# A change to a kernel

A Trainium2 kernel in raw Bass. Each change is traced through the code before it is run; then its result is given, and at the end why.

## The inputs

From the reference program:

~~~python
kernel_name = 'mk_xattn_ffn_d1_seqx_r8_0a059a'
~~~

The reference program's inputs, by name, type and shape:

~~~text
x: float32 [4, 256, 256]
ctx_1024: float32 [4, 256, 128]
L0_xattn_in_proj_w: float32 [256, 128]
L0_xattn_conv_w: float32 [256, 4]
L0_xattn_conv_b: float32 [256]
L0_xattn_x_proj_w: float32 [40, 256]
L0_xattn_dt_proj_w: float32 [256, 8]
L0_xattn_dt_proj_b: float32 [256]
L0_xattn_A_log: float32 [256, 16]
L0_xattn_D: float32 [256]
L0_ffn_Wg: float32 [256, 8]
L0_ffn_w1: float32 [8, 256, 1024]
L0_ffn_w2: float32 [8, 1024, 256]
~~~

## The kernel

This version passes the check below. Parts that the changes do not touch are left out, as marked.

~~~python
from contextlib import ExitStack
import numpy as np
import concourse.bass as bass
from concourse import mybir
F32 = mybir.dt.float32
F32R = mybir.dt.float32r
BF16 = mybir.dt.bfloat16
U32 = mybir.dt.uint32
ALU = mybir.AluOpType
ACT = mybir.ActivationFunctionType
AX = mybir.AxisListType
P = 128
B, L, DM = 4, 256, 256
DC = 128
DI, DS, TAPS, DR = 256, 16, 4, 8
EC = DI // P
T = B * L
TILES = T // P
HALVES = 2
HT = T // HALVES
HTILES = HT // P
HB = B // HALVES
NE, TOPK, DFF = 8, 2, 1024
CAP = (5 * T * TOPK // NE + 3) // 4
SLOTS = NE * CAP
ET = (CAP + P - 1) // P
EROWS = [min(P, CAP - t * P) for t in range(ET)]
FC = DFF // P
KC = DM // P
ROW = DM + 2
NROWS = T * TOPK
DROPPED = 8192.0
EPS = 1e-5
CB, DTB, DSK, ALOG, NCH = 0, 1, 2, 3, 3 + DS
CID, CTRI, CDST = 0, P, 2 * P
CIOTA = CDST + TILES * TOPK
NCONST = CIOTA + NE
BC = 2 * DS
XPC = 3 * BC + DR
WP = 4
FP = FC // WP
RING = 4
SUMS = 2
AHEAD = RING + 1
PROJ, DELTA, TURN, LOGIT, COUNT = 1, 3, 2, 4, 9
def halves(hb):
    return slice(hb * HT, (hb + 1) * HT)
def build(nc, x, ctx_t, inproj_t, xproj_t, dtproj_t, conv_w, chan, wg, w1, w2, consts, sel, out):
    xe_dram = nc.dram_tensor("expert_rows", [SLOTS, ROW], F32, kind="Internal").ap()
    res_dram = nc.dram_tensor("result_rows", [NROWS, DM], F32, kind="Internal").ap()
    last_dram = nc.dram_tensor("last_rows", [T, DM], F32, kind="Internal").ap()
    with ExitStack() as ctx:
        def alloc(stack, name, shape, dt=F32):
            return stack.enter_context(nc.sbuf_tensor(name, shape, dt))
        def sb(name, shape, dt=F32):
            return alloc(ctx, name, shape, dt)
# ... lines 57 to 63 left out
        w1hi = sb("w1hi", [P, KC, DFF], F32R)
# ... lines 65 to 97 left out
        def sm(name, shape, dt=F32):
            return alloc(scan_mem, name, shape, dt)
        xnat = sm("xnat", [P, TILES, DM])
        zst = sm("zst", [P, TILES, DM])
# ... lines 102 to 109 left out
        delta = sm("delta", [P, EC, T])
        du = sm("du", [P, EC, T])
# ... lines 112 to 115 left out
        bsb = [sm(f"bsb{i}", [P, HT]) for i in range(RING)]
        dbu = [sm(f"dbu{i}", [P, EC, HT]) for i in range(RING)]
# ... lines 118 to 138 left out
        ps = ctx.enter_context(nc.psum_tensor("ps", [P, 8, HT], F32))
        y = ps[:, 0:2, :].rearrange("p b (t e) -> p (b t) e", e=DI)
        WORK, CBANK, BBANK = 2, 4, 6
        PBANK, DBANK = [BBANK, WORK], [WORK, WORK + 1, WORK + 1, WORK]
        s = {n: ctx.enter_context(nc.semaphore(n)) for n in (
            "ctx_in0 ctx_in1 inp_in x_in small_in sel_in w1_in w2_in xe_in fill_made xe_filled res_filled "
            "z_stats z_rstd z_scale zs_done zt_psum zt_done wg_psum wg_done "
            "cw_in ch_in cw_done conv_psum u_done xp_psum dtlo_done hi_done stack_done "
            "dt_psum sp_abs sp_exp sp_relu sp_sum sp_ln delta_done du_done a_exp a_done "
            "b_psum b_done c_psum da_done scan_done dbu_done mult_done ysum_done "
            "y_half y_used x1_done ln_var ln_rstd ln_scale xn_done xt_psum xt_done lg_psum lg_done top_sub top_exp "
            "multi_done pos_psum pos_done gates_done slots_done scattered "
            "w1hi_done w1lo_done w2hi_done w2lo_done xet_psum xthi_done xtlo_done meta_done "
            "h_psum hthi_done htlo_done o_psum o_done r_psum r_act r_dve res_out "
            "res_in last_in0 last_in1 last_in2 last_in3 last_out last_dst part_done sum_done out_done dve_step").split()}
        block = ctx.enter_context(nc.Block())
        @block.sync
        def _(sp):
            sp.dma_start(inps[:], inproj_t).then_inc(s["inp_in"], 16)
            for hb in range(HALVES):
                sp.dma_start(ctxs[:, halves(hb)], ctx_t[:, halves(hb)]).then_inc(s[f"ctx_in{hb}"], 16)
            sp.dma_start(xnat[:], x).then_inc(s["x_in"], 16)
            sp.dma_start(cst[:], consts).then_inc(s["small_in"], 16)
            sp.dma_start(dtps[3 * BC:3 * BC + DR, :], dtproj_t).then_inc(s["small_in"], 16)
            sp.dma_start(wgs[:], wg).then_inc(s["small_in"], 16)
            sp.dma_start(sels[:], sel).then_inc(s["sel_in"], 16)
            sp.wait_ge(s["fill_made"], 1)
            sp.dma_start(xe_dram.rearrange("(t p) r -> p t r", p=P),
# ... lines 167 to 175 left out
            def rows_in(e):
                sp.dma_start(xe[:, 0:2, :], xe_dram[e * CAP:e * CAP + 2 * P].rearrange("(t p) r -> p t r", p=P)).then_inc(s["xe_in"], 16)
                sp.dma_start(xe[0:EROWS[2], 2, :], xe_dram[e * CAP + 2 * P:(e + 1) * CAP]).then_inc(s["xe_in"], 16)
# ... lines 179 to 205 left out
        def _(pool):
            nc.gpsimd.memset(onesf[:], 1.0)
            nc.gpsimd.memset(ones[:], 1.0)
            nc.gpsimd.memset(nhalf[:], -0.5)
            nc.gpsimd.memset(fill[:, 0:DM + 1], 0.0)
            nc.gpsimd.memset(fill[:, DM + 1:ROW], DROPPED).then_inc(s["fill_made"], 1)
            pool.sem_inc(s["dbu_done"], RING)
            pool.wait_ge(s["z_stats"], 1)
            pool.wait_ge(s["fill_made"], 1)
            nc.gpsimd.tensor_tensor(rz[:], vz[:], nhalf[:], ALU.pow).then_inc(s["z_rstd"], 1)
            def max_plus_exp(hb):
                for c in range(EC):
                    pool.wait_ge(s["sp_relu"], hb * EC + c + 1)
                    pool.wait_ge(s["sp_exp"], hb * EC + c + 1)
                    nc.gpsimd.tensor_tensor(spr[hb][:, c, :], spr[hb][:, c, :], spe[hb][:, c, :], ALU.add
                                            ).then_inc(s["sp_sum"], 1)
            def delta_u(hb):
                for c in range(EC):
                    pool.wait_ge(s["delta_done"], EC * hb + c + 1)
                    nc.gpsimd.tensor_tensor(du[:, c, halves(hb)], delta[:, c, halves(hb)],
                                            u[:, c, halves(hb)], ALU.mult).then_inc(s["du_done"], 1)
            def step(hb, g, r):
                pool.wait_ge(s["b_done"], g + 1)
                pool.wait_ge(s["scan_done"], g + 1)
                nc.gpsimd.tensor_tensor(dbu[r][:], du[:, :, halves(hb)],
                                        bsb[r][:, None, :].to_broadcast([P, EC, HT]), ALU.mult
                                        ).then_inc(s["dbu_done"], 1)
            def steps(hb, lo, hi):
                with pool.Fori(lo, hi) as i:
                    for r in range(RING):
                        step(hb, RING * i + r, r)
            def row_rstd(hb):
                tiles = slice(hb * HTILES, (hb + 1) * HTILES)
                pool.wait_ge(s["ln_var"], hb + 1)
                nc.gpsimd.tensor_tensor(rx[:, tiles], vx[:, tiles], nhalf[:, tiles], ALU.pow
                                        ).then_inc(s["ln_rstd"], 1)
            def send(hb):
                pool.wait_ge(s["gates_done"], hb + 1)
                pool.wait_ge(s["slots_done"], hb + 1)
                for j in range(hb * HTILES, (hb + 1) * HTILES):
                    pool.wait_ge(s["xn_done"], j + 1)
                    for k in range(TOPK):
                        nc.gpsimd.indirect_dma_start(
                            xe_dram, bass.IndirectOffsetOnAxis(ap=sloti[:, j, k:k + 1], axis=0),
                            xrow[:, j, k, :], None, bounds_check=SLOTS - 1, oob_is_err=False
                        ).then_inc(s["scattered"], 16)
            max_plus_exp(0)
            delta_u(0)
            pool.wait_ge(s["du_done"], EC)
            steps(0, 0, 2)
            max_plus_exp(1)
            steps(0, 2, 3)
            delta_u(1)
            steps(0, 3, 4)
            pool.wait_ge(s["du_done"], EC * HALVES)
            steps(1, 4, 6)
            row_rstd(0)
            steps(1, 6, 8)
            pool.wait_ge(s["xe_filled"], 16)
            send(0)
            row_rstd(1)
            send(1)
            pool.wait_ge(s["res_filled"], 32)
            def send_results(e):
                last = e == NE - 1
                for t in range(ET):
                    if t < 2:
                        pool.wait_ge(s["r_act"], 2 * e + t + 1)
                    else:
                        pool.wait_ge(s["r_dve"], e + 1)
                    rows = lastd[0:EROWS[t], t, :] if last else dst[0:EROWS[t], e * ET + t, :]
                    if last and t == 0:
# ... lines 278 to 282 left out
            for e in range(NE):
                pool.wait_ge(s["w2_in"], 16 * (e + 1))
                for m in range(WP):
                    fs = slice(m * FP, (m + 1) * FP)
                    pool.wait_ge(s["w2hi_done"], WP * e + m + 1)
                    nc.gpsimd.tensor_tensor(w2lo[:, fs, :], w2raw[:, fs, :], w2hi[:, fs, :].bitcast(F32),
                                            ALU.subtract).then_inc(s["w2lo_done"], 1)
# ... lines 290 to 293 left out
        def _(act):
            act.dma_start(cwb[:], conv_w[None, :, :].to_broadcast([P, TAPS, DI])).then_inc(s["cw_in"], 16)
            act.dma_start(ch[:], chan).then_inc(s["ch_in"], 16)
            act.dma_start(xps[:], xproj_t).then_inc(s["small_in"], 16)
            def conv_silu(hb):
                for c in range(EC):
                    act.wait_ge(s["conv_psum"], hb * EC + c + 1)
                    nc.scalar.activation(u[:, c, halves(hb)], ps[:, 2 + hb * EC + c, :], ACT.Silu,
                                         bias=ch[:, c, CB:CB + 1]).then_inc(s["u_done"], 1)
            def parts(hb):
                act.wait_ge(s["xp_psum"], hb + 1)
                nc.scalar.activation(dtlo[3 * BC:3 * BC + DR, halves(hb)],
                                     ps[3 * BC:3 * BC + DR, PBANK[hb], :], ACT.Copy
                                     ).then_inc(s["dtlo_done"], 1)
                if hb:
                    act.wait_ge(s["stack_done"], hb)
                nc.scalar.activation(rest[:], ps[0:3 * BC, PBANK[hb], :], ACT.Copy)
                nc.scalar.activation(stack[:, halves(hb)], ps[0:3 * BC, PBANK[hb], :], ACT.Copy
                                     ).then_inc(s["hi_done"], 1)
            def z_silu(tiles):
                for j in tiles:
                    ins = nc.scalar.activation(zs[:, j, :], xnat[:, j, :], ACT.Silu,
                                               bias=nmz[:, j:j + 1], scale=rz[:, j:j + 1])
                ins.then_inc(s["zs_done"], 1)
            def exps(hb, c):
                q = hb * EC + c
                v = ps[:, DBANK[q], :]
                act.wait_ge(s["dt_psum"], q + 1)
                nc.scalar.activation(spe[hb][:, c, :], v, ACT.Abs, bias=ch[:, c, DTB:DTB + 1]
                                     ).then_inc(s["sp_abs"], 1)
                nc.scalar.activation(spr[hb][:, c, :], v, ACT.Relu, bias=ch[:, c, DTB:DTB + 1]
                                     ).then_inc(s["sp_relu"], 1)
                act.wait_ge(s["sp_abs"], q + 1)
                nc.scalar.activation(spe[hb][:, c, :], spe[hb][:, c, :], ACT.Exp, scale=-1.0
                                     ).then_inc(s["sp_exp"], 1)
            def logs(hb):
                for c in range(EC):
                    act.wait_ge(s["sp_exp"], hb * EC + c + 1)
                    nc.scalar.activation(spl[hb][:, c, :], spe[hb][:, c, :], ACT.Ln, bias=1.0
                                         ).then_inc(s["sp_ln"], 1)
            act.wait_ge(s["ch_in"], 16)
            conv_silu(0)
            act.wait_ge(s["z_scale"], 1)
            z_silu(range(0, 4))
            parts(0)
            z_silu(range(4, 8))
            nc.scalar.activation(anegs[:], ch[:, :, ALOG:ALOG + DS], ACT.Exp).then_inc(s["a_exp"], 1)
            for c in range(EC):
                exps(0, c)
            logs(0)
            conv_silu(1)
            def b_copy(g):
                act.wait_ge(s["b_psum"], g + 1)
                act.wait_ge(s["dbu_done"], g + 1)
                nc.scalar.activation(bsb[g % RING][:], ps[:, BBANK + g % SUMS, :], ACT.Copy
                                     ).then_inc(s["b_done"], 1)
            def decay(g):
                hb, n = g // DS, g % DS
                act.wait_ge(s["scan_done"], g + 1)
                for c in range(EC):
                    if n == 0:
                        act.wait_ge(s["delta_done"], EC * hb + c + 1)
                    nc.scalar.activation(
                        da[g % RING][:, c, :].rearrange("p (b l) -> p b l", b=HB)[:, :, 1:L],
                        delta[:, c, halves(hb)].rearrange("p (b l) -> p b l", b=HB)[:, :, 1:L],
                        ACT.Exp, scale=anegs[:, c, n:n + 1]).then_inc(s["da_done"], 1)
            def x1_turned(hb, m):
                act.wait_ge(s["xt_psum"], 2 * hb + m + 1)
                nc.scalar.activation(xnt[:, :, m * 2 * P:(m + 1) * 2 * P],
                                     ps[:, WORK + m, :].rearrange("p (c t) -> p c t", c=KC),
                                     ACT.Copy).then_inc(s["xt_done"], 1)
            def logits_out(hb, m):
                act.wait_ge(s["lg_psum"], 2 * hb + m + 1)
                nc.scalar.activation(lg[:, hb * HTILES + 2 * m:hb * HTILES + 2 * m + 2, :],
                                     ps[:, WORK + m, 0:2 * NE].rearrange("p (t e) -> p t e", e=NE),
                                     ACT.Copy).then_inc(s["lg_done"], 1)
            def counts_out(hb):
                act.wait_ge(s["pos_psum"], hb + 1)
                nc.scalar.activation(cum[:], ps[:, WORK, 0:HTILES * NE].rearrange("p (t e) -> p t e", e=NE),
                                     ACT.Copy).then_inc(s["pos_done"], 1)
# ... lines 374 to 378 left out
            def top_exp(hb):
                act.wait_ge(s["top_sub"], hb + 1)
                tiles = slice(hb * HTILES, (hb + 1) * HTILES)
                nc.scalar.activation(etop[:, tiles, :], etop[:, tiles, :], ACT.Exp).then_inc(s["top_exp"], 1)
            act.wait_ge(s["a_done"], 2)
            for g in range(HALVES * DS):
                if g == 0:
                    b_copy(0)
                decay(g)
                if g + 1 < HALVES * DS:
                    b_copy(g + 1)
                n = g - RING
                if n == PROJ:
                    parts(1)
                if n in (DELTA, DELTA + 1):
                    exps(1, n - DELTA)
                if n == DELTA + 1:
                    logs(1)
                n -= DS
                if n in (TURN, TURN + 1):
                    x1_turned(0, n - TURN)
                if n in (LOGIT, LOGIT + 1):
                    logits_out(0, n - LOGIT)
                if n == COUNT:
                    counts_out(0)
# ... lines 404 to 423 left out
            def split_w2(e, m):
                fs = slice(m * FP, (m + 1) * FP)
                act.wait_ge(s["w2_in"], 16 * (e + 1))
                act.wait_ge(s["o_psum"], e)
                nc.scalar.activation(w2hi[:, fs, :], w2raw[:, fs, :], ACT.Copy).then_inc(s["w2hi_done"], 1)
            def rows_hi(e):
                act.wait_ge(s["xet_psum"], e + 1)
                nc.scalar.activation(xthi[:, :, bass.ds(e * CAP, CAP)], ps[:, 6:8, 0:CAP], ACT.Copy
                                     ).then_inc(s["xthi_done"], 1)
            def hidden_hi(e, f):
                act.wait_ge(s["h_psum"], e * FC + f + 1)
                nc.scalar.activation(hthi[:, f, :], ps[:, f % 4, 0:CAP], ACT.Relu).then_inc(s["hthi_done"], 1)
            def gated_rows(e):
                act.wait_ge(s["r_psum"], e + 1)
                act.wait_ge(s["res_out"], 16 * ET * e)
                for t in range(2):
                    nc.scalar.activation(eo[:, t, :], ps[:, 6, t * DM:(t + 1) * DM], ACT.Copy,
                                         scale=gates[:, bass.ds(e * ET + t, 1), 0]).then_inc(s["r_act"], 1)
            def expert(e, first, last):
                for f in range(FC):
                    hidden_hi(e, f)
                    if f < WP:
                        split_w2(e, f)
                    if f == FC // 2 + 1 and not first:
                        gated_rows(e - 1)
                if not last:
                    rows_hi(e + 1)
                    for m in range(WP):
                        split_w1(e + 1, m)
                act.wait_ge(s["o_psum"], e + 1)
                nc.scalar.activation(eot[:], ps[:, 4:6, 0:CAP], ACT.Copy).then_inc(s["o_done"], 1)
            for m in range(WP):
                split_w1(0, m)
# ... lines 457 to 462 left out
        @block.tensor
        def _(pe):
            pe.sem_inc(s["ysum_done"], SUMS)
            pe.wait_ge(s["fill_made"], 1)
            for _ in range(11):
                nc.tensor.matmul(ps[:, BBANK + 1, 0:P], onesf[:], onesf[:], start=True, stop=True)
            def conv(hb):
                for c in range(EC):
                    acc = ps[:, 2 + hb * EC + c, :].rearrange("p (b l) -> p b l", b=HB)
                    src = ctxs[:, halves(hb)].rearrange("p (b l) -> p b l", b=HB)
                    for k in range(TAPS):
                        ins = nc.tensor.matmul(acc[:, :, k:L], cwb[:, TAPS - 1 - k, c * P:(c + 1) * P],
                                               src[:, :, 0:L - k], start=(k == 0), stop=(k == TAPS - 1),
                                               skip_group_check=True)
                    ins.then_inc(s["conv_psum"], 1)
            def x_proj(hb):
                pe.wait_ge(s["u_done"], EC * (hb + 1))
                for c in range(EC):
                    ins = nc.tensor.matmul(ps[0:XPC, PBANK[hb], :], xps[:, c, :], u[:, c, halves(hb)],
                                           start=(c == 0), stop=(c == EC - 1))
                ins.then_inc(s["xp_psum"], 1)
            def dt_proj(hb, c):
                pe.wait_ge(s["dtlo_done"], hb + 1)
                nc.tensor.matmul(ps[:, DBANK[hb * EC + c], :], dtps[3 * BC:3 * BC + DR, c * P:(c + 1) * P],
                                 dtlo[3 * BC:3 * BC + DR, halves(hb)], start=True, stop=True
                                 ).then_inc(s["dt_psum"], 1)
            def z_turn(m):
                for n in range(4):
                    j, c = 2 * m + n // 2, n % 2
                    ins = nc.tensor.transpose(
                        ps[:, m % 2, n * P:(n + 1) * P],
                        zs[:, (j // 2) * 2 + c, (j % 2) * P:(j % 2 + 1) * P], ident)
                ins.then_inc(s["zt_psum"], 1)
            def b_cast(hb, g, n, par):
                if not isinstance(g, int) or g >= SUMS:
                    pe.wait_ge(s["b_done"], g - SUMS + 1)
                nc.tensor.matmul(ps[:, BBANK + par, :], sels[:, bass.ds(n * P, P)], stack[:, halves(hb)],
                                 start=True, stop=True).then_inc(s["b_psum"], 1)
            def c_cast(hb, g, n, par):
                pe.wait_ge(s["mult_done"], g + 1)
                nc.tensor.matmul(ps[:, CBANK + par, :], sels[:, bass.ds((DS + n) * P, P)],
                                 stack[:, halves(hb)], start=True, stop=True).then_inc(s["c_psum"], 1)
            def state_sum(g, par, last=False):
                pe.wait_ge(s["mult_done"], g + SUMS + 1)
                for t in range(HTILES):
                    for c in range(EC):
                        ins = nc.tensor.matmul(y[:, t, c * P:(c + 1) * P], hc[par][:, c, t * P:(t + 1) * P],
                                               ident, start=False, stop=last, skip_group_check=True)
                    if last and t == 1:
                        ins.then_inc(s["y_half"], 1)
                ins.then_inc(s["ysum_done"], 1)
            def turn_x1(hb, m):
                pe.wait_ge(s["x1_done"], 2 * hb + m + 1)
                for c in range(KC):
                    for t in range(2):
                        ins = nc.tensor.transpose(
                            ps[:, WORK + m, (2 * c + t) * P:(2 * c + t + 1) * P],
                            x1[:, hb * HTILES + 2 * m + t, c * P:(c + 1) * P], ident)
                ins.then_inc(s["xt_psum"], 1)
            def logits(hb, m):
                pe.wait_ge(s["wg_done"], 1)
                pe.wait_ge(s["xt_done"], 2 * hb + m + 1)
                for t in range(2):
                    for c in range(KC):
                        tile = 2 * m + t
                        ins = nc.tensor.matmul(ps[:, WORK + m, t * NE:(t + 1) * NE],
                                               xnt[:, c, tile * P:(tile + 1) * P], wgs[:, c, :],
                                               start=(t == 0 and c == 0), stop=(c == KC - 1),
                                               skip_group_check=True)
                ins.then_inc(s["lg_psum"], 1)
# ... lines 533 to 540 left out
                for j in range(hb * HTILES):
                    last = nc.tensor.matmul(before, ones[:], multi[:, j:j + 1, :].to_broadcast([P, HTILES, NE]),
                                            start=False, stop=False, skip_group_check=True)
                last.then_inc(s["pos_psum"], 1)
            pe.wait_ge(s["ctx_in0"], 16)
            pe.wait_ge(s["cw_done"], 1)
            conv(0)
            pe.wait_ge(s["small_in"], 64)
            for c in range(KC):
                ins = nc.tensor.matmul(ps[:, 0, 0:NE], onesf[:], wgs[:, c, :], start=(c == 0),
                                       stop=(c == KC - 1))
            ins.then_inc(s["wg_psum"], 1)
            x_proj(0)
            for c in range(EC):
                dt_proj(0, c)
            pe.wait_ge(s["ctx_in1"], 16)
            conv(1)
            pe.wait_ge(s["sel_in"], 16)
            pe.wait_ge(s["stack_done"], 1)
            b_cast(0, 0, 0, 0)
            b_cast(0, 1, 1, 1)
            pe.wait_ge(s["wg_done"], 1)
            for m in range(4):
                pe.wait_ge(s["zs_done"], m // 2 + 1)
                if m >= 2:
                    pe.wait_ge(s["zt_done"], m - 1)
                z_turn(m)
            def open_sums(hb):
                for t in range(HTILES):
                    for c in range(EC):
                        nc.tensor.matmul(y[:, t, c * P:(c + 1) * P],
                                         u[:, c, hb * HT + t * P:hb * HT + (t + 1) * P], diagd[:, c, :],
                                         start=(t % 2 == 0 and c == 0), stop=False, skip_group_check=True)
            def step(hb, n, par):
                g = hb * DS + n
                for cast, lead in ((c_cast, 1), (b_cast, AHEAD)):
                    if not isinstance(n, int) or n + lead < DS:
                        cast(hb, g + lead, n + lead, (par + lead) % SUMS)
                    elif hb + 1 < HALVES:
                        cast(hb + 1, g + lead, n + lead - DS, (par + lead) % SUMS)
                if not isinstance(n, int) or n > 0 or hb > 0:
                    if isinstance(n, int) and n == 0:
                        state_sum(g - 1, 1 - par, last=True)
                    else:
                        state_sum(g - 1, 1 - par)
            pe.wait_ge(s["u_done"], EC * HALVES)
            c_cast(0, 0, 0, 0)
            for n in range(2, AHEAD):
                b_cast(0, n, n, n % SUMS)
            pe.wait_ge(s["zt_done"], 4)
            pe.wait_ge(s["a_done"], 2)
            open_sums(0)
            for n in range(6):
                step(0, n, n % 2)
                if n == PROJ:
                    pe.wait_ge(s["sp_relu"], 1)
                    x_proj(1)
                if n in (DELTA, DELTA + 1):
                    pe.wait_ge(s["sp_relu"], EC)
                    if n == DELTA + 1:
                        pe.wait_ge(s["hi_done"], 2)
                    dt_proj(1, n - DELTA)
            with pe.Fori(3, 5) as i:
                for par in range(2):
                    step(0, 2 * i + par, par)
            pe.wait_ge(s["stack_done"], 2)
            for n in range(10, DS):
                step(0, n, n % 2)
            step(1, 0, 0)
            c_cast(1, DS + 2, 2, 0)
            b_cast(1, DS + 1 + AHEAD, 1 + AHEAD, (1 + AHEAD) % SUMS)
            pe.wait_ge(s["y_used"], 1)
            open_sums(1)
            state_sum(DS, 0)
            def route(n):
                if n in (TURN, TURN + 1):
                    pe.wait_ge(s["sp_relu"], EC * HALVES)
                    turn_x1(0, n - TURN)
                if n in (LOGIT, LOGIT + 1):
                    logits(0, n - LOGIT)
                if n == COUNT:
                    pe.wait_ge(s["lg_done"], 2)
                    counts(0)
# ... lines 624 to 642 left out
            def split_mm(out_, hi_a, lo_a, hi_b, lo_b, start, stop):
                nc.tensor.matmul(out_, hi_a, hi_b, start=start, stop=False)
                nc.tensor.matmul(out_, hi_a, lo_b, start=False, stop=False)
                return nc.tensor.matmul(out_, lo_a, hi_b, start=False, stop=stop)
            def turn_rows(e):
                pe.wait_ge(s["xe_in"], 32 * (e + 1))
                for c in range(KC):
                    for t in range(ET):
                        ins = nc.tensor.transpose(ps[:, 6 + c, t * P:t * P + EROWS[t]],
                                                  xe[0:EROWS[t], t, c * P:(c + 1) * P],
                                                  cst[0:EROWS[t], CID:CID + EROWS[t]])
                ins.then_inc(s["xet_psum"], 1)
            def turn_results(e):
                pe.wait_ge(s["o_done"], e + 1)
                for t in range(ET):
                    for c in range(KC):
                        ins = nc.tensor.transpose(
                            ps[0:EROWS[t], 6 + t // 2, (t % 2) * DM + c * P:(t % 2) * DM + (c + 1) * P],
                            eot[:, c, t * P:t * P + EROWS[t]], ident)
                ins.then_inc(s["r_psum"], 1)
            def expert(e, first, last):
                pe.wait_ge(s["xthi_done"], e + 1)
                pe.wait_ge(s["xtlo_done"], e + 1)
                slots = bass.ds(e * CAP, CAP)
                for f in range(FC):
                    if f % FP == 0:
                        pe.wait_ge(s["w1hi_done"], WP * e + f // FP + 1)
                        pe.wait_ge(s["w1lo_done"], WP * e + f // FP + 1)
                    if f >= 4:
                        pe.wait_ge(s["htlo_done"], e * FC + f - 3)
                    fs = slice(f * P, (f + 1) * P)
                    for c in range(KC):
                        ins = split_mm(ps[:, f % 4, 0:CAP], w1hi[:, c, fs], w1lo[:, c, fs],
                                       xthi[:, c, slots], xtlo[:, c, slots], c == 0, c == KC - 1)
                    ins.then_inc(s["h_psum"], 1)
                    if f == FC // 2 - 1 and not first:
                        turn_results(e - 1)
                if not last:
                    if not first:
                        pe.wait_ge(s["r_act"], 2 * e)
                        pe.wait_ge(s["r_dve"], e)
                    turn_rows(e + 1)
                pe.wait_ge(s["o_done"], e)
                for f in range(FC):
                    if f % FP == 0:
                        pe.wait_ge(s["w2hi_done"], WP * e + f // FP + 1)
                        pe.wait_ge(s["w2lo_done"], WP * e + f // FP + 1)
                    pe.wait_ge(s["htlo_done"], e * FC + f + 1)
                    for c in range(KC):
                        cs = slice(c * P, (c + 1) * P)
                        ins = split_mm(ps[:, 4 + c, 0:CAP], w2hi[:, f, cs], w2lo[:, f, cs],
                                       hthi[:, f, :], htlo[:, f, :], f == 0, f == FC - 1)
                ins.then_inc(s["o_psum"], 1)
            turn_rows(0)
            expert(0, True, False)
            with pe.Fori(1, NE - 1) as e:
                expert(e, False, False)
            expert(NE - 1, False, True)
            pe.wait_ge(s["r_act"], 2 * (NE - 1))
            turn_results(NE - 1)
        @block.vector
        def _(dve):
            linked = [0]
            def link(ins):
                linked[0] += 1
                ins.then_inc(s["dve_step"], 1)
                dve.wait_ge(s["dve_step"], linked[0])
# ... lines 710 to 731 left out
            def parts(hb):
                cols = halves(hb)
                dve.wait_ge(s["hi_done"], hb + 1)
                link(nc.vector.tensor_tensor(rest[:], rest[:], stack[:, cols], ALU.subtract))
                nc.vector.tensor_copy(stack[BC:2 * BC, cols], rest[BC:2 * BC, :])
                link(nc.vector.tensor_copy(stack[2 * BC:3 * BC, cols], rest[2 * BC:3 * BC, :]))
                nc.vector.tensor_tensor(stack[2 * BC:3 * BC, cols], rest[2 * BC:3 * BC, :],
                                        stack[2 * BC:3 * BC, cols], ALU.subtract
                                        ).then_inc(s["stack_done"], 1)
            def softplus(hb):
                for c in range(EC):
                    dve.wait_ge(s["sp_exp"], hb * EC + c + 1)
                    ins = nc.vector.tensor_scalar(delta[:, c, halves(hb)], spe[hb][:, c, :], 1.0, -1.0,
                                                  ALU.add, ALU.add)
                link(ins)
                for c in range(EC):
                    d = delta[:, c, halves(hb)]
                    dve.wait_ge(s["sp_sum"], hb * EC + c + 1)
                    ins = nc.vector.tensor_tensor(d, spr[hb][:, c, :], d, ALU.subtract)
                link(ins)
                for c in range(EC):
                    d = delta[:, c, halves(hb)]
                    dve.wait_ge(s["sp_ln"], hb * EC + c + 1)
                    nc.vector.tensor_tensor(d, spl[hb][:, c, :], d, ALU.add).then_inc(s["delta_done"], 1)
            def z_turned(m):
                dve.wait_ge(s["zt_psum"], m + 1)
                nc.vector.tensor_copy(zst[:, 2 * m:2 * m + 2, :], ps[:, m % 2, :]
                                      .rearrange("p (j d) -> p j d", j=2)).then_inc(s["zt_done"], 1)
            parts(0)
            dve.wait_ge(s["ch_in"], 16)
            dve.wait_ge(s["small_in"], 64)
            for c in range(EC):
                ins = nc.vector.tensor_scalar(diagd[:, c, :], ident, ch[:, c, DSK:DSK + 1], None, ALU.mult)
            ins.then_inc(s["a_done"], 1)
            nc.vector.tensor_copy(tri[:], cst[:, CTRI:CTRI + P])
            for j in range(TILES):
                nc.vector.tensor_copy(xrow[:, j, :, DM + 1], cst[:, CDST + TOPK * j:CDST + TOPK * (j + 1)])
            dve.wait_ge(s["a_exp"], 1)
            nc.vector.tensor_scalar(anegs[:], anegs[:], -1.0, None, ALU.mult).then_inc(s["a_done"], 1)
            softplus(0)
            dve.sem_inc(s["mult_done"], SUMS)
            for m in range(4):
                z_turned(m)
            def scan(g, r):
                dve.wait_ge(s["mult_done"], g + 1)
                dve.wait_ge(s["da_done"], EC * (g + 1))
                dve.wait_ge(s["dbu_done"], g + RING + 1)
                nc.vector.tensor_tensor_scan(h[r % SUMS][:].rearrange("p c t -> p (c t)"),
                                             da[r][:].rearrange("p c t -> p (c t)"),
                                             dbu[r][:].rearrange("p c t -> p (c t)"), 0.0,
                                             ALU.mult, ALU.add).then_inc(s["scan_done"], 1)
            def mult(g, r):
                dve.wait_ge(s["scan_done"], g + RING + 1)
                dve.wait_ge(s["c_psum"], g + 1)
                dve.wait_ge(s["ysum_done"], g + 1)
                bank = CBANK + r % SUMS
                nc.vector.tensor_tensor(hc[r % SUMS][:], h[r % SUMS][:],
                                        ps[:, bank:bank + 1, :].to_broadcast([P, EC, HT]),
                                        ALU.mult).then_inc(s["mult_done"], 1)
            def step(g, r):
                scan(g + 1, (r + 1) % RING)
                mult(g, r)
            def steps(lo, hi):
                with dve.Fori(lo, hi) as i:
                    for r in range(RING):
                        step(RING * i + r, r)
            def gate_y(hb, m):
                tiles = slice(hb * HTILES + 2 * m, hb * HTILES + 2 * m + 2)
                return nc.vector.tensor_tensor(x1[:, tiles, :], y[:, 2 * m:2 * m + 2, :], zst[:, tiles, :],
                                               ALU.mult)
            def add_x(hb, m):
                tiles = slice(hb * HTILES + 2 * m, hb * HTILES + 2 * m + 2)
                nc.vector.tensor_tensor(x1[:, tiles, :], x1[:, tiles, :], xnat[:, tiles, :], ALU.add
                                        ).then_inc(s["x1_done"], 1)
# ... lines 806 to 855 left out
                                                    scalar=float(CAP), in1=pos[:, tiles, :],
                                                    op0=ALU.mult, op1=ALU.add))
                link(nc.vector.tensor_scalar(pos[:, tiles, :], pos[:, tiles, :], float(CAP), DROPPED,
                                             ALU.is_ge, ALU.mult))
                nc.vector.tensor_tensor(sloti[:, tiles, :], slot[:, tiles, :], pos[:, tiles, :], ALU.add
                                        ).then_inc(s["slots_done"], 1)
            scan(0, 0)
            steps(0, 1)
            parts(1)
            steps(1, 2)
            softplus(1)
            steps(2, 4)
            step(DS, 0)
            dve.wait_ge(s["ysum_done"], DS + SUMS)
            gate_y(0, 0)
            gate_y(0, 1).then_inc(s["y_used"], 1)
            step(DS + 1, 1)
            dve.wait_ge(s["y_used"], 1)
# ... lines 874 to 899 left out
            def rows_lo(e):
                slots = bass.ds(e * CAP, CAP)
                dve.wait_ge(s["xe_in"], 32 * (e + 1))
                for t0, t1, rows in ((0, 2, P), (2, 3, EROWS[2])):
                    tiles = bass.ds(e * ET + t0, t1 - t0)
                    nc.vector.tensor_copy(gates[0:rows, tiles, :], xe[0:rows, t0:t1, DM:DM + 1])
                    nc.vector.tensor_copy(dst[0:rows, tiles, :], xe[0:rows, t0:t1, DM + 1:ROW]
                                          ).then_inc(s["meta_done"], 1)
                dve.wait_ge(s["xthi_done"], e + 1)
                nc.vector.tensor_tensor(xtlo[:, :, slots], ps[:, 6:8, 0:CAP], xthi[:, :, slots].bitcast(F32),
                                        ALU.subtract).then_inc(s["xtlo_done"], 1)
            def hidden_lo(e, f):
                dve.wait_ge(s["hthi_done"], e * FC + f + 1)
                nc.vector.scalar_tensor_tensor(out=htlo[:, f, :], in0=ps[:, f % 4, 0:CAP], scalar=0.0,
                                               in1=hthi[:, f, :].bitcast(F32), op0=ALU.max,
                                               op1=ALU.subtract).then_inc(s["htlo_done"], 1)
            def gated_rows(e):
                t = ET - 1
                dve.wait_ge(s["r_psum"], e + 1)
                dve.wait_ge(s["res_out"], 16 * ET * e)
                nc.vector.tensor_scalar(eo[0:EROWS[t], t, :], ps[0:EROWS[t], 7, 0:DM],
                                        gates[0:EROWS[t], bass.ds(e * ET + t, 1), 0], None, ALU.mult
                                        ).then_inc(s["r_dve"], 1)
            def expert(e, first, last):
                for f in range(FC):
                    hidden_lo(e, f)
                    if f == FC // 2 + 1 and not first:
                        gated_rows(e - 1)
                if not last:
                    rows_lo(e + 1)
                    for m in range(WP):
                        low_w1(e + 1, m)
            for m in range(WP):
# ... lines 933 to 938 left out
                number = xe[0:rows, t0:t1, DM + 1:ROW]
                link(nc.vector.tensor_scalar(over[0:rows, t0:t1, :], number, float(T), float(T),
                                             ALU.is_ge, ALU.mult))
                nc.vector.tensor_tensor(lastd[0:rows, t0:t1, :], number, over[0:rows, t0:t1, :], ALU.subtract
                                        ).then_inc(s["last_dst"], 1)
            expert(NE - 1, False, True)
            dve.wait_ge(s["res_in"], 16 * TOPK)
            for k in range(TOPK):
                for q in range(2):
                    tiles = slice(4 * q, 4 * q + 4)
                    if k:
                        dve.wait_ge(s["part_done"], q + 1)
                    nc.vector.tensor_tensor(x1[:, tiles, :], x1[:, tiles, :], resl[:, k, tiles, :], ALU.add
                                            ).then_inc(s["part_done"], 1)
            gated_rows(NE - 1)
            dve.wait_ge(s["part_done"], 2 * TOPK)
            for q in range(4):
                tiles = slice(2 * q, 2 * q + 2)
                dve.wait_ge(s[f"last_in{q}"], 16)
                nc.vector.tensor_tensor(x1[:, tiles, :], x1[:, tiles, :], lastl[:, tiles, :], ALU.add
                                        ).then_inc(s["sum_done"], 1)
def kernel(x, ctx_1024, L0_xattn_in_proj_w, L0_xattn_conv_w, L0_xattn_conv_b, L0_xattn_x_proj_w,
# ... lines 961 to 965 left out
    def by_chunk(a):
        a = np.asarray(a)
        return a.reshape(a.shape[0] // P, P, -1).transpose(1, 0, 2)
# ... lines 969 to 997 left out
    for name, a in arrays.items():
        a = np.ascontiguousarray(a)
        feed["in_" + name] = a
        ins[name] = nc.dram_tensor("in_" + name, a.shape, mybir.dt.from_np(a.dtype), kind="ExternalInput").ap()
    out = nc.dram_tensor("out", [T, DM], F32, kind="ExternalOutput").ap()
# ... lines 1003 to 1006 left out
~~~

## The check

Each version is built for the chip and then run in the instruction-level simulator with its race detector on. The run must end, and the outputs must be finite and agree with the reference within bounds. A version can fail by a data race, a semaphore race, a deadlock, NaN or inf, wrong values, a read of memory that it has not written, or a refusal by the build. The simulator fills memory that was never written with NaN and refuses most reads of bytes that still belong to an earlier tile.

## Change 1, to the kernel above

~~~diff
--- before.py
+++ after.py
@@ -42,7 +42,9 @@
 RING = 4
 SUMS = 2
 AHEAD = RING + 1
-PROJ, DELTA, TURN, LOGIT, COUNT = 1, 3, 2, 4, 9
+PROJ, DELTA, ZTURN, TURN, LOGIT, COUNT = 2, 4, 8, 2, 4, 9
+SILU = RING - 1
+ZEARLY = 3
 def halves(hb):
     return slice(hb * HT, (hb + 1) * HT)
 def build(nc, x, ctx_t, inproj_t, xproj_t, dtproj_t, conv_w, chan, wg, w1, w2, consts, sel, out):
@@ -145,7 +147,7 @@
             "z_stats z_rstd z_scale zs_done zt_psum zt_done wg_psum wg_done "
             "cw_in ch_in cw_done conv_psum u_done xp_psum dtlo_done hi_done stack_done "
             "dt_psum sp_abs sp_exp sp_relu sp_sum sp_ln delta_done du_done a_exp a_done "
-            "b_psum b_done c_psum da_done scan_done dbu_done mult_done ysum_done "
+            "b_psum first_dbu b_done c_psum da_done scan_done dbu_done mult_done ysum_done "
             "y_half y_used x1_done ln_var ln_rstd ln_scale xn_done xt_psum xt_done lg_psum lg_done top_sub top_exp "
             "multi_done pos_psum pos_done gates_done slots_done scattered "
             "w1hi_done w1lo_done w2hi_done w2lo_done xet_psum xthi_done xtlo_done meta_done "
@@ -209,7 +211,7 @@
             nc.gpsimd.memset(nhalf[:], -0.5)
             nc.gpsimd.memset(fill[:, 0:DM + 1], 0.0)
             nc.gpsimd.memset(fill[:, DM + 1:ROW], DROPPED).then_inc(s["fill_made"], 1)
-            pool.sem_inc(s["dbu_done"], RING)
+            pool.sem_inc(s["dbu_done"], RING + 1)
             pool.wait_ge(s["z_stats"], 1)
             pool.wait_ge(s["fill_made"], 1)
             nc.gpsimd.tensor_tensor(rz[:], vz[:], nhalf[:], ALU.pow).then_inc(s["z_rstd"], 1)
@@ -250,13 +252,13 @@
                             xrow[:, j, k, :], None, bounds_check=SLOTS - 1, oob_is_err=False
                         ).then_inc(s["scattered"], 16)
             max_plus_exp(0)
-            delta_u(0)
             pool.wait_ge(s["du_done"], EC)
-            steps(0, 0, 2)
+            for g in range(1, RING):
+                step(0, g, g)
+            steps(0, 1, 3)
             max_plus_exp(1)
-            steps(0, 2, 3)
+            steps(0, 3, 4)
             delta_u(1)
-            steps(0, 3, 4)
             pool.wait_ge(s["du_done"], EC * HALVES)
             steps(1, 4, 6)
             row_rstd(0)
@@ -298,7 +300,7 @@
             def conv_silu(hb):
                 for c in range(EC):
                     act.wait_ge(s["conv_psum"], hb * EC + c + 1)
-                    nc.scalar.activation(u[:, c, halves(hb)], ps[:, 2 + hb * EC + c, :], ACT.Silu,
+                    nc.scalar.activation(u[:, c, halves(hb)], ps[:, WORK + c, :], ACT.Silu,
                                          bias=ch[:, c, CB:CB + 1]).then_inc(s["u_done"], 1)
             def parts(hb):
                 act.wait_ge(s["xp_psum"], hb + 1)
@@ -334,17 +336,22 @@
             act.wait_ge(s["ch_in"], 16)
             conv_silu(0)
             act.wait_ge(s["z_scale"], 1)
-            z_silu(range(0, 4))
+            z_silu(range(ZEARLY))
             parts(0)
-            z_silu(range(4, 8))
             nc.scalar.activation(anegs[:], ch[:, :, ALOG:ALOG + DS], ACT.Exp).then_inc(s["a_exp"], 1)
             for c in range(EC):
                 exps(0, c)
             logs(0)
-            conv_silu(1)
+            def z_turned(m):
+                act.wait_ge(s["zt_psum"], m + 1)
+                nc.scalar.activation(zst[:, 2 * m:2 * m + 2, :],
+                                     ps[:, WORK + m % 2, :].rearrange("p (j d) -> p j d", j=2), ACT.Copy
+                                     ).then_inc(s["zt_done"], 1)
             def b_copy(g):
                 act.wait_ge(s["b_psum"], g + 1)
                 act.wait_ge(s["dbu_done"], g + 1)
+                if g == RING:
+                    act.wait_ge(s["first_dbu"], 1)
                 nc.scalar.activation(bsb[g % RING][:], ps[:, BBANK + g % SUMS, :], ACT.Copy
                                      ).then_inc(s["b_done"], 1)
             def decay(g):
@@ -387,6 +394,9 @@
                 decay(g)
                 if g + 1 < HALVES * DS:
                     b_copy(g + 1)
+                if g == SILU:
+                    conv_silu(1)
+                    z_silu(range(ZEARLY, TILES))
                 n = g - RING
                 if n == PROJ:
                     parts(1)
@@ -394,6 +404,8 @@
                     exps(1, n - DELTA)
                 if n == DELTA + 1:
                     logs(1)
+                if ZTURN <= n < ZTURN + TILES // 2:
+                    z_turned(n - ZTURN)
                 n -= DS
                 if n in (TURN, TURN + 1):
                     x1_turned(0, n - TURN)
@@ -444,7 +456,7 @@
                     hidden_hi(e, f)
                     if f < WP:
                         split_w2(e, f)
-                    if f == FC // 2 + 1 and not first:
+                    if f == 3 and not first:
                         gated_rows(e - 1)
                 if not last:
                     rows_hi(e + 1)
@@ -466,9 +478,9 @@
             pe.wait_ge(s["fill_made"], 1)
             for _ in range(11):
                 nc.tensor.matmul(ps[:, BBANK + 1, 0:P], onesf[:], onesf[:], start=True, stop=True)
-            def conv(hb):
-                for c in range(EC):
-                    acc = ps[:, 2 + hb * EC + c, :].rearrange("p (b l) -> p b l", b=HB)
+            def conv(hb, c):
+                if True:
+                    acc = ps[:, WORK + c, :].rearrange("p (b l) -> p b l", b=HB)
                     src = ctxs[:, halves(hb)].rearrange("p (b l) -> p b l", b=HB)
                     for k in range(TAPS):
                         ins = nc.tensor.matmul(acc[:, :, k:L], cwb[:, TAPS - 1 - k, c * P:(c + 1) * P],
@@ -490,7 +502,7 @@
                 for n in range(4):
                     j, c = 2 * m + n // 2, n % 2
                     ins = nc.tensor.transpose(
-                        ps[:, m % 2, n * P:(n + 1) * P],
+                        ps[:, WORK + m % 2, n * P:(n + 1) * P],
                         zs[:, (j // 2) * 2 + c, (j % 2) * P:(j % 2 + 1) * P], ident)
                 ins.then_inc(s["zt_psum"], 1)
             def b_cast(hb, g, n, par):
@@ -544,7 +556,8 @@
                 last.then_inc(s["pos_psum"], 1)
             pe.wait_ge(s["ctx_in0"], 16)
             pe.wait_ge(s["cw_done"], 1)
-            conv(0)
+            for c in range(EC):
+                conv(0, c)
             pe.wait_ge(s["small_in"], 64)
             for c in range(KC):
                 ins = nc.tensor.matmul(ps[:, 0, 0:NE], onesf[:], wgs[:, c, :], start=(c == 0),
@@ -553,18 +566,6 @@
             x_proj(0)
             for c in range(EC):
                 dt_proj(0, c)
-            pe.wait_ge(s["ctx_in1"], 16)
-            conv(1)
-            pe.wait_ge(s["sel_in"], 16)
-            pe.wait_ge(s["stack_done"], 1)
-            b_cast(0, 0, 0, 0)
-            b_cast(0, 1, 1, 1)
-            pe.wait_ge(s["wg_done"], 1)
-            for m in range(4):
-                pe.wait_ge(s["zs_done"], m // 2 + 1)
-                if m >= 2:
-                    pe.wait_ge(s["zt_done"], m - 1)
-                z_turn(m)
             def open_sums(hb):
                 for t in range(HTILES):
                     for c in range(EC):
@@ -583,29 +584,44 @@
                         state_sum(g - 1, 1 - par, last=True)
                     else:
                         state_sum(g - 1, 1 - par)
-            pe.wait_ge(s["u_done"], EC * HALVES)
+            pe.wait_ge(s["sel_in"], 16)
+            pe.wait_ge(s["stack_done"], 1)
+            b_cast(0, 0, 0, 0)
+            b_cast(0, 1, 1, 1)
             c_cast(0, 0, 0, 0)
-            for n in range(2, AHEAD):
+            pe.wait_ge(s["ctx_in1"], 16)
+            pe.wait_ge(s["sp_relu"], 1)
+            conv(1, 0)
+            b_cast(0, 2, 2, 0)
+            pe.wait_ge(s["sp_relu"], EC)
+            conv(1, 1)
+            pe.wait_ge(s["a_done"], 2)
+            pe.wait_ge(s["wg_done"], 1)
+            open_sums(0)
+            for n in range(3, AHEAD):
                 b_cast(0, n, n, n % SUMS)
-            pe.wait_ge(s["zt_done"], 4)
-            pe.wait_ge(s["a_done"], 2)
-            open_sums(0)
             for n in range(6):
                 step(0, n, n % 2)
                 if n == PROJ:
-                    pe.wait_ge(s["sp_relu"], 1)
                     x_proj(1)
                 if n in (DELTA, DELTA + 1):
-                    pe.wait_ge(s["sp_relu"], EC)
                     if n == DELTA + 1:
                         pe.wait_ge(s["hi_done"], 2)
                     dt_proj(1, n - DELTA)
-            with pe.Fori(3, 5) as i:
+            with pe.Fori(3, ZTURN // 2) as i:
                 for par in range(2):
                     step(0, 2 * i + par, par)
-            pe.wait_ge(s["stack_done"], 2)
-            for n in range(10, DS):
+            pe.wait_ge(s["sp_relu"], EC * HALVES)
+            pe.wait_ge(s["zs_done"], 2)
+            for n in range(ZTURN, DS):
+                if n + AHEAD == DS:
+                    pe.wait_ge(s["stack_done"], 2)
                 step(0, n, n % 2)
+                m = n - ZTURN
+                if m < TILES // 2:
+                    if m >= 2:
+                        pe.wait_ge(s["zt_done"], m - 1)
+                    z_turn(m)
             step(1, 0, 0)
             c_cast(1, DS + 2, 2, 0)
             b_cast(1, DS + 1 + AHEAD, 1 + AHEAD, (1 + AHEAD) % SUMS)
@@ -614,7 +630,7 @@
             state_sum(DS, 0)
             def route(n):
                 if n in (TURN, TURN + 1):
-                    pe.wait_ge(s["sp_relu"], EC * HALVES)
+                    pe.wait_ge(s["zt_done"], TILES // 2)
                     turn_x1(0, n - TURN)
                 if n in (LOGIT, LOGIT + 1):
                     logits(0, n - LOGIT)
@@ -675,7 +691,7 @@
                         ins = split_mm(ps[:, f % 4, 0:CAP], w1hi[:, c, fs], w1lo[:, c, fs],
                                        xthi[:, c, slots], xtlo[:, c, slots], c == 0, c == KC - 1)
                     ins.then_inc(s["h_psum"], 1)
-                    if f == FC // 2 - 1 and not first:
+                    if f == 1 and not first:
                         turn_results(e - 1)
                 if not last:
                     if not first:
@@ -693,6 +709,10 @@
                         ins = split_mm(ps[:, 4 + c, 0:CAP], w2hi[:, f, cs], w2lo[:, f, cs],
                                        hthi[:, f, :], htlo[:, f, :], f == 0, f == FC - 1)
                 ins.then_inc(s["o_psum"], 1)
+            pe.wait_ge(s["scattered"], 16 * (TILES * TOPK - 1))
+            pe.wait_ge(s["w1hi_done"], WP)
+            for _ in range(9):
+                nc.tensor.matmul(ps[:, 4, :], w1hi[:, 0, 0:P], w1hi[:, 0, 0:HT], start=True, stop=True)
             turn_rows(0)
             expert(0, True, False)
             with pe.Fori(1, NE - 1) as e:
@@ -753,10 +773,6 @@
                     d = delta[:, c, halves(hb)]
                     dve.wait_ge(s["sp_ln"], hb * EC + c + 1)
                     nc.vector.tensor_tensor(d, spl[hb][:, c, :], d, ALU.add).then_inc(s["delta_done"], 1)
-            def z_turned(m):
-                dve.wait_ge(s["zt_psum"], m + 1)
-                nc.vector.tensor_copy(zst[:, 2 * m:2 * m + 2, :], ps[:, m % 2, :]
-                                      .rearrange("p (j d) -> p j d", j=2)).then_inc(s["zt_done"], 1)
             parts(0)
             dve.wait_ge(s["ch_in"], 16)
             dve.wait_ge(s["small_in"], 64)
@@ -770,8 +786,6 @@
             nc.vector.tensor_scalar(anegs[:], anegs[:], -1.0, None, ALU.mult).then_inc(s["a_done"], 1)
             softplus(0)
             dve.sem_inc(s["mult_done"], SUMS)
-            for m in range(4):
-                z_turned(m)
             def scan(g, r):
                 dve.wait_ge(s["mult_done"], g + 1)
                 dve.wait_ge(s["da_done"], EC * (g + 1))
@@ -859,12 +873,22 @@
                                              ALU.is_ge, ALU.mult))
                 nc.vector.tensor_tensor(sloti[:, tiles, :], slot[:, tiles, :], pos[:, tiles, :], ALU.add
                                         ).then_inc(s["slots_done"], 1)
+            dve.wait_ge(s["delta_done"], EC)
+            for c in range(EC):
+                nc.vector.tensor_tensor(du[:, c, halves(0)], delta[:, c, halves(0)], u[:, c, halves(0)],
+                                        ALU.mult).then_inc(s["du_done"], 1)
+            dve.wait_ge(s["du_done"], EC)
+            dve.wait_ge(s["b_done"], 1)
+            nc.vector.tensor_tensor(dbu[0][:], du[:, :, halves(0)],
+                                    bsb[0][:, None, :].to_broadcast([P, EC, HT]), ALU.mult
+                                    ).then_inc(s["first_dbu"], 1)
+            dve.wait_ge(s["first_dbu"], 1)
             scan(0, 0)
-            steps(0, 1)
+            steps(0, 2)
             parts(1)
-            steps(1, 2)
+            steps(2, 3)
             softplus(1)
-            steps(2, 4)
+            steps(3, 4)
             step(DS, 0)
             dve.wait_ge(s["ysum_done"], DS + SUMS)
             gate_y(0, 0)
@@ -923,7 +947,7 @@
             def expert(e, first, last):
                 for f in range(FC):
                     hidden_lo(e, f)
-                    if f == FC // 2 + 1 and not first:
+                    if f == 3 and not first:
                         gated_rows(e - 1)
                 if not last:
                     rows_lo(e + 1)
@@ -942,6 +966,7 @@
                 nc.vector.tensor_tensor(lastd[0:rows, t0:t1, :], number, over[0:rows, t0:t1, :], ALU.subtract
                                         ).then_inc(s["last_dst"], 1)
             expert(NE - 1, False, True)
+            gated_rows(NE - 1)
             dve.wait_ge(s["res_in"], 16 * TOPK)
             for k in range(TOPK):
                 for q in range(2):
@@ -950,7 +975,6 @@
                         dve.wait_ge(s["part_done"], q + 1)
                     nc.vector.tensor_tensor(x1[:, tiles, :], x1[:, tiles, :], resl[:, k, tiles, :], ALU.add
                                             ).then_inc(s["part_done"], 1)
-            gated_rows(NE - 1)
             dve.wait_ge(s["part_done"], 2 * TOPK)
             for q in range(4):
                 tiles = slice(2 * q, 2 * q + 2)
~~~

### Trace

1. Hunks in order.
- Constants: PROJ 2, DELTA 4, new ZTURN 8, SILU 3, ZEARLY 3.
- New semaphore `first_dbu`; `dbu_done` seed 4→5.
- Pool: `delta_u(0)` dropped, g=1..3 unrolled, `max_plus_exp(1)` before g=12, `delta_u(1)` after g=15.
- ACT: `conv_silu` reads banks 2,3; late `z_silu`; `z_turned` on ACT; `b_copy(4)` waits `first_dbu`; gating at f==3.
- PE: conv and z_turn on banks 2,3; casts and opening sums reordered; `turn_results` at f==1; nine matmuls into bank 4 after a wait on `scattered`.
- DVE: `z_turned` dropped; `du` half 0 and `dbu[0]` added; parts(1) and softplus(1) later; gating moved.

2. `dbu_done`. Pool step g≥1 leaves 5+g. `scan(g)` waits g+5, so it meets step g; scan(0) meets the seed and is covered by `dve.wait_ge(s["first_dbu"], 1)`. `b_copy(g)` waits g+1: g=5 wants 6, step 1, the last reader of bsb[1]. g=4 wants 5, the seed alone; does it overwrite bsb[0] early? `if g == RING: act.wait_ge(s["first_dbu"], 1)` closes it. At g=16 it wants 17, step 12, the reader of bsb[0].

3. DVE `du`. Inputs are delta (waits `delta_done` 2) and u half 0. DVE never waits `u_done`, but parts(0) waited `hi_done`, which ACT raises after conv_silu(0), and ScalarE's queue is strict FIFO. Pool's `du_done` 2 comes from DVE; its own two come later, after delta_u(1), and total 4. `dbu[0]` is rewritten by Pool step 4, which waits scan_done 5. `decay` at g=0 and `mult`'s wait g+RING+1 imply a seed of 4 in unseen text, so 5 is scan 0. All operands are fp32 in SBUF, legal on VectorE.

4. Banks 2 and 3. conv(0) → conv_silu(0) (`u_done` 2, met in x_proj(0)) → dt_proj(0) → Abs and Relu. conv(1,0) waits sp_relu 1, conv(1,1) waits sp_relu 2; Abs precedes Relu on ACT. Then x_proj(1) on bank 2 waits u_done 4, dt_proj(1,0) on bank 3 follows that wait, dt_proj(1,1) on bank 2 waits hi_done 2. z_turn waits sp_relu 4, then for m=2 zt_done 1 and m=3 zt_done 2. turn_x1 waits zt_done 4. Each reuse has its reader awaited. Bank 0: open_sums waits wg_done 1. Bank 4 has no conv any more; c_cast(0) meets the mult_done seed.

5. Prologue progress. Could ACT block on conv(1) while PE blocks on ACT? b_cast(2) needs b_done 1, b_cast(3) needs 2, b_cast(4) needs 3. ACT reaches b_copy(2) after decay(1), needing b_psum 3, already issued. b_copy(4) needs b_psum 5 and first_dbu; DVE makes that from b_done 1. conv(1) is issued before b_cast(3). No cycle.

6. Middle trips. ACT g=6 runs parts(1): b_copy(7) needs b_cast(7), issued in PE step 2 before x_proj(1). PE n=4 waits dtlo_done 2, which needs ACT g=6, thus scan 2 only. exps(1) at ACT g=8 and 9 need dt_psum 3 and 4 from PE n=4 and 5. b_copy(10) needs b_cast(10), PE step 5. PE before n=8 waits sp_relu 4, ACT g=9, needing scan 5. DVE parts(1) follows mult(7), which needs PE step 6.

7. z turns. z_silu is called twice and raises zs_done once per call: 2. ACT g=12 does z_turned(0); decay(12) needs scan 8, b_copy(13) needs PE step 8. PE z_turn(2) after step 10 waits zt_done 1. At g=15, b_copy(16) needs b_cast(16) in PE step 11, behind stack_done 2 (DVE after g=7), and dbu_done 17, Pool step 12, behind max_plus_exp(1), fed at ACT g=9. softplus(1) follows scan(12), also step 12; its sp_sum is already made. delta_u(1) then feeds step 16 before scan(16). No cycle.

8. Does gate_y on DVE read `zst` before ACT wrote it? It follows `step(DS, 0)`, whose scan(17) waits da_done 36; decay(17) is later on ACT than z_turned(3) at g=15, and ACT is FIFO. Ordered.

9. PE half-1 casts: n=11 gives n+AHEAD=16, the first b_cast of half 1, and the stack wait sits there. The loop `Fori(3, 4)` covers n=6,7, with largest lead 12<16.

10. Experts. turn_results(e-1) at f==1 overwrites banks 6,7; xthi_done and xtlo_done e+1 were awaited at entry, o_done e inside. ACT and DVE gate after f=3; PE's f=4 asks only htlo of f=0. turn_rows(e+1) still waits r_act 2e and r_dve e. Final gating on DVE needs r_psum 8 and res_out 336, neither produced by the additions behind it. send_results is partly left out, but its printed waits are on r_act and r_dve.

11. Warm matmuls. w1hi is guarded by `w1hi_done` 4; bank 4's last multiply was awaited by the state sums; the moving operand is 512 columns, one bank. Space and data are fine.

12. The wait itself: `pe.wait_ge(s["scattered"], 16 * (TILES * TOPK - 1))` is 240 of 256. `send` issues sixteen indirect DMAs, each `.then_inc(s["scattered"], 16)`, with no wait on an earlier completion between them. Which increments meet 240? The Trainium skill on DMA says SWDGE's 16 engines each post +1 independently and that two DMAs in flight on one semaphore fill each other's count. Fifteen complete DMAs, or sixteen partly complete ones, both give 240. A single pool queue does not close this: the same skill denies any order across engines.

13. Does anything use rows on that wait? The matmuls read only w1hi, and turn_rows waits xe_in, so values are safe. The printed code otherwise awaits concurrent DMA groups at full count (`small_in` 64, `res_in` 32, `res_filled` 32) or gives each its own semaphore (`ctx_in0`, `ctx_in1`, `last_in0..3`). The 240 wait is the exception.

14. Weighing: buffers, banks and progress close, with zst (step 8) the riskiest new data access. Aliases in unseen allocations cannot be tested. The one unclosed place is the partial count on `scattered`, an ambiguous wait on every schedule with scatters in flight, harmless to data. The forecast is a semaphore race, with real doubt if the detector takes the pool queue's completions as ordered.

Verdict before the run: it fails with a semaphore race (chance of passing: 45 in 100).

### Result

The version failed with a semaphore race.

~~~text
SemaphoreRace: PE (I-1634) waits for semaphore $166 scattered >= 240, which can be met by Pool (I-310) (incremented it to 16), Pool (I-313) (incremented it to 32), Pool (I-317) (incremented it to 48), Pool (I-320) (incremented it to 64), Pool (I-324) (incremented it to 80), Pool (I-327) (incremented it to 96), Pool (I-331) (incremented it to 112), Pool (I-334) (incremented it to 128), Pool (I-342) (incremented it to 144), Pool (I-345) (incremented it to 160), Pool (I-349) (incremented it to 176), Pool (I-352) (incremented it to 192), Pool (I-356) (incremented it to 208), Pool (I-359) (incremented it to 224), Pool (I-363) (incremented it to 240) and also by Pool (I-313) (incremented it to 32), Pool (I-317) (incremented it to 48), Pool (I-320) (incremented it to 64), Pool (I-324) (incremented it to 80), Pool (I-327) (incremented it to 96), Pool (I-331) (incremented it to 112), Pool (I-334)
~~~

## Trying a fix

Steps 12 and 14 found it: the wait for `scattered` at 240 counts 15 of the 16 scatters issued from Pool, so the message's I-310 to I-363 or a set starting at I-313 can meet it; the text is cut there. The wait must count all 256.

~~~diff
--- before.py
+++ after.py
@@ -710,5 +710,5 @@
                                        hthi[:, f, :], htlo[:, f, :], f == 0, f == FC - 1)
                 ins.then_inc(s["o_psum"], 1)
-            pe.wait_ge(s["scattered"], 16 * (TILES * TOPK - 1))
+            pe.wait_ge(s["scattered"], 16 * TILES * TOPK)
             pe.wait_ge(s["w1hi_done"], WP)
             for _ in range(9):
~~~

`send(0)` and `send(1)` issue 8 tiles times 2 scatters, each adding 16, which is 256. The wait now needs every increment, so only one set can meet it, and the nine matmuls stay ahead of `turn_rows(0)`. No scatter depends on PE work behind the wait, so no deadlock should follow. The remaining risk is a second fault hidden by the first, such as aliased memory in left-out allocations; it weighs less than the closed count. Chance of passing: 86 in 100.

The patched version passed the check.

The run confirms that the full count cures the ambiguous wait, with no other fault on the simulated schedule; the patched version was not run on a chip. Only one line changed, so the other hunks were tested together and none is proven alone. The warm matmuls give up any overlap with the last scatter in flight. Their operands never needed the scattered rows. That no scatter depends on PE work behind the wait could not be read in full, since the lines that raise `gates_done` and `xn_done` are left out; the run that passed met no deadlock.

## Why change 1 failed

For a wait for at least a count of DMA increments, an uncounted increment is safe only when ordered after the wait or after the increments that the wait counted. The message and the Trainium skill's DMA page, which says that nothing orders DMAs across engines, give no such order here. Before the change, the printed PE code had no wait on this semaphore.

On a chip this wait guards no scattered data. The matmuls behind it read `w1hi`, which `w1hi_done` covers, and write bank 4, which the expert's second layer reopens with `start` at `f == 0`. `turn_rows` waits for `xe_in`. Only the checker objects; a chip was not run.

The trace in hindsight. The forecast was right, and for the real cause; step 12 decided it.

Step 10 is false in "PE's f=4 asks only htlo of f=0". With FP = 2, f = 4 also waits for `w1hi_done` and `w1lo_done` at `WP * e + 3`.

The result settles step 14's doubt for this wait: the checker does not take the increments of `scattered` by the pool queue's scatters as ordered among themselves. The patched version keeps the other changes, so in the simulator they raise no fault.

Step 3 inferred the `scan_done` seed of 4 from its waits. Step 10 rests in part on left-out lines of `send_results`, and step 11 on the left-out `split_w1` and the left-out calls of the last state sums.

To carry over. When a change adds a wait on a semaphore that several DMAs in flight share, multiply out the increments: a count below their total can be met by different subsets, even where the data read behind the wait is guarded elsewhere, unless the increments left out are ordered after the wait or after the ones counted.
